# A change to a kernel

A Trainium2 kernel in Tile for eight cores. Each change is traced through the code before it is run; then its result is given, and at the end why.

## The inputs

From the reference program:

~~~python
kernel_name = 'mk_adj_resnorm_d2_adj_r2_9b1f3f'
~~~

The reference program's inputs, by name, type and shape, before any split over the cores:

~~~text
x: bfloat16 [8, 1024, 256]
adj: bfloat16 [1024, 1024]
L0_gnn_W: bfloat16 [256, 256]
L0_gnn_a: bfloat16 [512, 1]
L0_gnn_beta: bfloat16 [1]
L1_gnn_w3_w: bfloat16 [256, 512]
L1_gnn_w3_b: bfloat16 [256]
L1_gnn_u3_w: bfloat16 [256, 256]
L1_gnn_u3_b: bfloat16 [256]
L1_gnn_w4_w: bfloat16 [256, 512]
L1_gnn_w4_b: bfloat16 [256]
L1_gnn_w5_w: bfloat16 [256, 512]
L1_gnn_w5_b: bfloat16 [256]
L1_gnn_u5_w: bfloat16 [256, 256]
L1_gnn_u5_b: bfloat16 [256]
~~~

## The kernel

This version passes the check below.

~~~python
from contextlib import ExitStack
import concourse.bass as bass
import concourse.tile as tile
from concourse import mybir
from concourse.kernels.custom_comms.operand import get_peer_info
from concourse.libnrt import ArmIdentity
from concourse.masks import make_identity
F32 = mybir.dt.float32
BF = mybir.dt.bfloat16
HF = mybir.dt.float16
AF = mybir.ActivationFunctionType
OP = mybir.AluOpType
ET = mybir.EngineType
P = 128
N = 1024
D = 256
T = 8
H = 512
EPS = 1e-5
ATTENTION_ORDER = """
px.0.0 px.0.1 wx xe.0.0 wa.1.0 wa.1.1 xe.0.1 wb.0 wb.1 p2.0 wa.0.0 wa.0.1 cw px.1.0 px.1.1 ps.0 sc.0 xe.1.0 xe.1.1 p2.1 sm.0 s8.0 lh.0 s2.0 lah.0 s8.1 lh.1 s2.1 lah.1 ps.1 sc.1 sm.1 ph.0 hx.0 ph.1 hx.1 pt ph.2 ph.3 hx.2 ato hx.3 lk.1 w4f ms.0 w4e la.1 bet lp.1 lk.2 wm u5f nx.0 xp.0 u3f ms.1 d3f rd.0 u5e bc w5f u3e la.2 dg.0 lp.2 tA.0 nx.1 xp.1 bias lk.3 tB.0 eA.0 ms.2 eB.0 lp.3 atA.0 lk.4 nx.2 atB.0 xp.2 rd.1 m.0 la.3 dg.1 lp.4 lk.5 ms.3 tA.1 eA.1 tB.1 rd.2 x.0 la.4 xm.0 dg.2 es.0 eB.1 nx.3 atA.1 lp.5 bn.0 ag.0 la.5 ve.0 rs.0 atB.1 tA.2 xp.3 lk.6 m.1 rd.3 no.0 xm.1 eA.2 tB.2 x.1 dg.3 atA.2 eB.2 lp.6 ms.4 nx.4 es.1 w5e bn.1 ag.1 d3e atB.2 ve.1 m.2 rs.1 tA.3 ms.5 fa.0.0 eA.3 th.0 fa.0.1 tB.3 x.2 kh.0 xm.2 xp.4 nx.5 es.2 no.1 atA.3 la.6 bn.2 eB.3 rd.4 th.1 ag.2 ve.2 dg.4 xp.5 rs.2 kh.1 atB.3 m.3 xm.3 x.3 tA.4 ms.6 rd.5 nx.6 tB.4 no.2 eA.4 eB.4 lk.7 fa.1.0 dg.5 fa.1.1 es.3 bn.3 la.7 atA.4 atB.4 ag.3 xp.6 tA.5 m.4 lp.7 tB.5 ms.7 x.4 eA.5 fa.2.1 ve.3 rs.3 xm.4 rd.6 nx.7 no.3 fa.2.0 es.4 eB.5 bn.4 xp.7 atA.5 dg.6 atB.5 m.5 tA.6 eA.6 ag.4 tB.6 fa.3.0 ve.4 rd.7 rs.4 no.4 fa.3.1 dg.7 x.5 xm.5 eB.6 tA.7 es.5 bn.5 eA.7 atA.6 ag.5 ve.5 atB.6 th.2 m.6 x.6 rs.5 kh.2 th.3 fa.4.1 tB.7 no.5 xt.6 u.6 eB.7 kh.3 bn.6 atA.7 atB.7 xx.7 ag.6 th.4 fa.5.1 ve.6 fa.4.0 rs.6 va.7 kh.4 ub.7 no.6 th.5 fa.5.0 bn.7 th.6 ag.7 u3c.1 kh.5 kh.6 ve.7 rs.7 no.7 fa.6.1 fa.6.0 th.7 fa.7.0 tb fa.7.1 eaD.0 eaD.1 u3c.0 eaA.0 eaA.1 kh.7
"""
ELU_PE = []
FOLDS = {"w5": lambda nc: nc.scalar.copy, "u5": lambda nc: nc.scalar.copy, "d3": lambda nc: nc.scalar.copy}
XT_ACT = ((1, 0), (0, 1))
S8_ACT = (0, 1)
WARM = 5
SPLIT = 640
LAST_CHUNKS = [(0, 256, 0), (256, 256, 1), (512, 256, 2), (768, 128, 3), (896, 128, 0)]
LAST_ORDER = """
hbT.1 lo.1 lo.0 back.1 back.0 lo.2 bk.1 bk.0 hi.0 u3.0.0 la.0 hi.2 w4.0.0 u3.0.1 u3.2.0 w4.0.1 la.2 r.0.0 w4.2.0 r.0.1 u3.2.1 r.2.0
w4.2.1 d3.0.1 d3.0.0 r.2.1 z.0.1 rh.0.0 d3.2.0 d3.2.1 z.0.0 hbT.0 z.2.1 z.2.0 rh.2.0 hbT.2 rh.0.1 hb.4.0 w5.0.1 rh.2.1 zh.0 u5.0.1
zp.0 w5.0.0 zh.2 u5.0.0 hv.0.1 hv.0.0 zm.0.1 zm.0.0 w5.2.1 ad.0.1 u5.2.1 ad.0.0 hv.2.1 hi.1 tot.0 w5.2.0 zm.2.1 u5.2.0 bn.1 ag.1
hbT.3 u3.1.0 la.1 hv.2.0 w4.1.0 bn.0 r.1.0 zp.2 ag.0 u3.1.1 zm.2.0 w4.1.1 ve.1 ad.2.0 r.1.1 ad.2.1 rh.1.1 rs.1 ve.0 lo.3 rh.1.0
tot.2 nb.1 rs.0 og.1 bn.5 sd.1 d3.1.1 d3.1.0 bn.4 ag.5 z.1.1 ve.5 hi.3 w5.1.0 z.1.0 la.3 rs.5 u5.1.0 og.0 w5.1.1 u5.1.1 sd.0 hi.4
nb.5 u3.4.0 hv.1.0 ag.4 hv.1.1 u3.3.0 zh.1 ve.4 zp.1 u3.3.1 zm.1.0 ad.1.0 rs.4 la.4 w4.3.0 w4.3.1 og.5 zm.1.1 u3.4.1 ad.1.1 w4.4.0
r.3.1 r.3.0 tot.1 w4.4.1 w5.4.0 r.4.0 og.4 bn.2 r.4.1 w5.3.0 rh.3.0 d3.3.0 d3.3.1 ag.2 z.3.1 z.3.0 sd.5 w5.3.1 bn.3 rh.4.1 w5.4.1
rh.4.0 d3.4.1 d3.4.0 rh.3.1 sd.4 ve.2 z.4.1 u5.4.1 u5.4.0 z.4.0 rs.2 ag.3 ve.3 zh.3 rs.3 base.4 nb.3 hv.4.1 og.2 zh.4 u5.3.0 hv.4.0
zm.4.1 u5.3.1 neg.4 hv.3.0 zm.4.0 sd.2 tot.4 zp.3 hv.3.1 zm.3.0 zm.3.1 ad.3.0 og.3 ad.3.1 tot.3 bn.7 ag.7 sd.3 ve.7 rs.7 bn.6 ag.6
ve.6 rs.6 og.7 og.6 sd.7 sd.6
"""
def input_shard_spec():
    return {"x": (("core_a", "core_b", "hbm"), None, None)}
def kernel(tc, ins, outs):
    nc = tc.nc
    x = ins["x"][0]
    adj = ins["adj"]
    out = outs[0]
    groups = [list(range(8))]
    with (
        tc.sbuf_pool(name="const", bufs=1) as cst,
        tc.sbuf_pool(name="state", bufs=1) as st,
        tc.sbuf_pool(name="work", bufs=2) as wk,
        tc.sbuf_pool(name="att", bufs=3) as at,
        tc.sbuf_pool(name="small", bufs=6) as sm,
        tc.psum_pool(name="psb", bufs=2) as psB,
        tc.psum_pool(name="psa", bufs=1) as psA,
        tc.manual_schedule(engines={ET.PE, ET.DVE, ET.Activation, ET.Pool, ET.SP}),
        ExitStack() as stack,
    ):
        x_nat = cst.tile([P, T, D], BF, name="x_nat")
        xr = x.rearrange("(t p) d -> p t d", p=P)
        w_nat = cst.tile([P, 2, D], BF, name="w_nat")
        arow = cst.tile([P, 512], BF, name="arow")
        ga = ins["L0_gnn_a"].rearrange("f o -> o f")
        nc.sync.dma_start(out=x_nat[:, 0:4], in_=xr[:, 0:4])
        nc.sync.dma_start(out=w_nat[:], in_=ins["L0_gnn_W"].rearrange("(k p) f -> p k f", p=P))
        for a in (1, 0):
            nc.sync.dma_start(out=arow[:, a * D:(a + 1) * D], in_=ga[:, a * D:(a + 1) * D].broadcast_to([P, D]))
        nc.sync.dma_start(out=x_nat[:, 4:8], in_=xr[:, 4:8])
        adj_nat = [cst.tile([P, N], BF, name=f"adj{t}") for t in range(T)]
        nc.sync.dma_start(out=adj_nat[0][:], in_=adj[0:P, :])
        beta = cst.tile([P, 1], BF, name="beta")
        nc.sync.dma_start(out=beta[:], in_=ins["L0_gnn_beta"].rearrange("(o f) -> o f", o=1).broadcast_to([P, 1]))
        pid = nc.sync.partition_id()
        adj_own = cst.tile([P, N], BF, name="adj_own")
        nc.sync.dma_start(out=adj_own[:], in_=adj[bass.ds(pid * P, P), :])
        wraw = {}
        for nm, w in (("L1_gnn_w4_w", 512), ("L1_gnn_u3_w", 256), ("L1_gnn_w5_w", 512), ("L1_gnn_u5_w", 256), ("L1_gnn_w3_w", 512)):
            wraw[nm] = cst.tile([P, 2, w], BF, name="raw_" + nm)
        def load_adj(*ts):
            for t in ts:
                nc.sync.dma_start(out=adj_nat[t][:], in_=adj[t * P:(t + 1) * P, :])
        def load_w(*nms):
            for nm in nms:
                nc.sync.dma_start(out=wraw[nm][:], in_=ins[nm].rearrange("(o p) i -> p o i", p=P))
        load_adj(1)
        load_w("L1_gnn_w4_w", "L1_gnn_u3_w")
        load_adj(2)
        load_w("L1_gnn_w5_w", "L1_gnn_u5_w", "L1_gnn_w3_w")
        load_adj(3, 4, 5, 6, 7)
        braw = cst.tile([P, 5, 2], BF, name="braw")
        for k, nm in enumerate(("L1_gnn_w3_b", "L1_gnn_u3_b", "L1_gnn_w4_b", "L1_gnn_w5_b", "L1_gnn_u5_b")):
            nc.sync.dma_start(out=braw[:, k, :], in_=ins[nm].rearrange("(o p) -> p o", p=P))
        ident = cst.tile([P, P], BF, name="ident")
        make_identity(nc, ident[:])
        warm = cst.tile([P, H], BF, name="warm")
        nc.vector.memset(warm[:], 0.0)
        nhalf = cst.tile([P, 4], F32, name="nhalf")
        nc.vector.memset(nhalf[:], -0.5)
        nident = cst.tile([P, P], BF, name="nident")
        nc.vector.tensor_scalar(nident[:], ident[:], -1.0, None, OP.mult)
        betaf = cst.tile([P, 1], F32, name="betaf")
        sig = cst.tile([P, 1], F32, name="sig")
        dgb = cst.tile([P, P], BF, name="dgb")
        bias_r = cst.tile([P, 2], F32, name="bias_r")
        bias_z = cst.tile([P, 2], F32, name="bias_z")
        bias_h = cst.tile([P, 2], F32, name="bias_h")
        adjT_own = cst.tile([P, T, P], BF, name="adjT_own")
        adjT = cst.tile([P, T, T, P], BF, name="adjT")
        wT = {k: cst.tile([P, 2, D], BF, name="wT_" + k) for k in ("w4", "u3", "d3", "w5", "u5")}
        xT = cst.tile([P, 2, N], BF, name="xT")
        hext = cst.tile([P, T, D], BF, name="hext")
        s1 = [cst.tile([P, 4], F32, name=f"s1{c}") for c in range(2)]
        s1_02 = [cst.tile([P, 4], F32, name=f"s1_02{c}") for c in range(2)]
        s2b08 = cst.tile([P, N], HF, name="s2b08")
        s2b02 = cst.tile([P, N], HF, name="s2b02")
        hN = [st.tile([P, T, D], BF, name=f"hN{s}") for s in range(3)]
        hT = [st.tile([P, 2, N], BF, name=f"hT{s}") for s in range(3)]
        every = [st.tile([P, 8, D], BF, name=f"every{t}") for t in range(T)]
        wp = psB.tile([P, H], F32, tag="hp", name="wp")
        for q in range(WARM):
            nc.tensor.matmul(wp[:], warm[:, 0:P], warm[:], start=True, stop=True)
        wa = [cst.tile([P, 2], F32, name=f"wa{a}") for a in range(2)]
        wa1 = cst.tile([P, 2], BF, name="wa1")
        wa2b = [cst.tile([P, P], BF, name=f"wa2b{k}") for k in range(2)]
        pxs, p2s, s1p, es = {}, {}, {}, {}
        def half_cols(c):
            return slice(c * H, (c + 1) * H)
        def w_times_a(a, k):
            scr = wk.tile([P, D], F32, name="scr")
            nc.vector.tensor_tensor_reduce(scr[:], w_nat[:, k, :], arow[:, a * D:(a + 1) * D], 1.0, 0.0, OP.mult, OP.add, wa[a][:, k:k + 1])
        def spread_wa(k):
            nc.vector.tensor_copy(wa2b[k][:], wa[1][:, k:k + 1].broadcast_to([P, P]))
        def keep_wa1():
            nc.vector.tensor_copy(wa1[:], wa[0][:])
        def turn_x(c, k):
            px = pxs[c, k] = psB.tile([P, H], BF, tag=("tr", "hp")[c], name="px")
            for q in range(4):
                nc.tensor.transpose(px[:, q * P:(q + 1) * P], x_nat[:, 4 * c + q, k * P:(k + 1) * P], ident[:])
        def keep_x(c, k):
            (nc.scalar.copy if XT_ACT[c][k] else nc.vector.tensor_copy)(xT[:, k, half_cols(c)], pxs[c, k][:])
        def sum2(c):
            p2s[c] = psA.tile([P, H], F32, tag=f"acc{c}0", name="p2")
            for k in range(2):
                nc.tensor.matmul(p2s[c][:], wa2b[k][:], xT[:, k, half_cols(c)], start=k == 0, stop=k == 1)
        def sum1(c):
            s1p[c] = psA.tile([P, 4], F32, tag=f"acc{c}1", name="ps1")
            for t in range(4):
                for k in range(2):
                    nc.tensor.matmul(s1p[c][:, t:t + 1], xT[:, k, (4 * c + t) * P:(4 * c + t + 1) * P], wa1[:, k:k + 1], start=k == 0, stop=k == 1)
        def keep_s1(c):
            nc.vector.tensor_copy(s1[c][:], s1p[c][:])
        def fifth_s1(c):
            nc.vector.tensor_scalar(s1_02[c][:], s1[c][:], 0.2, None, OP.mult)
        def keep_08(c):
            if S8_ACT[c]:
                nc.scalar.mul(s2b08[:, half_cols(c)], p2s[c][:], 0.8)
            else:
                nc.vector.tensor_scalar(s2b08[:, half_cols(c)], p2s[c][:], 0.8, None, OP.mult)
        def keep_02(c):
            nc.vector.tensor_scalar(s2b02[:, half_cols(c)], s2b08[:, half_cols(c)], 0.25, None, OP.mult)
        def lh(c):
            if not c:
                es[0] = at.tile([P, N], HF, name="lk")
            nc.vector.tensor_scalar(es[0][:, half_cols(c)], s2b08[:, half_cols(c)], s1[0][:, 0:1], s1_02[0][:, 0:1], OP.add, OP.max)
        def lah(c):
            nc.vector.tensor_tensor(es[0][:, half_cols(c)], es[0][:, half_cols(c)], s2b02[:, half_cols(c)], OP.add)
        def warm_one():
            wp = psB.tile([P, H], F32, tag="hp", name="wp")
            nc.tensor.matmul(wp[:], warm[:, 0:P], warm[:], start=True, stop=True)
        xw = {}
        def x_times_w(i):
            xw[i] = psA.tile([P, 2, D], F32, tag=("acc01", "acc11", "acc00", "acc10")[i], name="ph")
            for q in range(2):
                for k in range(2):
                    nc.tensor.matmul(xw[i][:, q, :], xT[:, k, (2 * i + q) * P:(2 * i + q + 1) * P], w_nat[:, k, :], start=k == 0, stop=k == 1)
        def keep_xw(i):
            nc.scalar.copy(hext[:, 2 * i:2 * i + 2, :], xw[i][:])
        own = {}
        def turn_adj():
            own["pt"] = psB.tile([P, T, P], BF, tag="tr", name="pt")
            for mt in range(T):
                nc.tensor.transpose(own["pt"][:, mt, :], adj_own[:, mt * P:(mt + 1) * P], ident[:])
        def keep_adj():
            nc.scalar.copy(adjT_own[:], own["pt"][:])
        agc = ExitStack()
        adj_cc = agc.enter_context(tc.collective(replica_groups=groups, shared_outs=[adjT[:]], sems=1))
        def send_adj():
            own["inc"] = adj_cc.remote_dma_broadcast_einops(adjT[:], adjT_own[:], remote_sem=adj_cc.sems[0], repeat="R p t n -> S p R t n")
        def await_adj():
            adj_cc.wait_inc(adj_cc.sems[0], own["inc"], acquire=[adjT[:]])
            agc.close()
        spec = {
            "w4": [("L1_gnn_w4_w", 0, 1), ("L1_gnn_w4_w", 1, 1)],
            "u3": [("L1_gnn_u3_w", 0, 1)],
            "w5": [("L1_gnn_w5_w", 0, 1), ("L1_gnn_w5_w", 1, 1)],
            "u5": [("L1_gnn_u5_w", 0, 1)],
            "d3": [("L1_gnn_w3_w", 0, 1), ("L1_gnn_w3_w", 1, 1), ("L1_gnn_w4_w", 0, -1), ("L1_gnn_w4_w", 1, -1)],
        }
        folded = {}
        def weights(key, slot):
            pw = (psB if slot in ("tr", "hp") else psA).tile([P, 2, D], F32, tag=slot, name="pw")
            terms = spec[key]
            for ik in range(2):
                for o in range(2):
                    for q, (nm, half, sg) in enumerate(terms):
                        nc.tensor.matmul(pw[:, ik, o * P:(o + 1) * P], wraw[nm][:, o, half * D + ik * P:half * D + (ik + 1) * P],
                                         ident[:] if sg > 0 else nident[:], start=q == 0, stop=q == len(terms) - 1)
            folded[key] = pw
        def keep_weights(key, copy):
            copy(wT[key][:], folded.pop(key)[:])
        pes, dens, rdens, dgs, ptrs, peTs, hps, parts, lns, pht = ({} for _ in range(10))
        def lk(t):
            es[t] = at.tile([P, N], HF, name="lk")
            nc.vector.tensor_scalar(es[t][:], s2b08[:], s1[t // 4][:, t % 4:t % 4 + 1], s1_02[t // 4][:, t % 4:t % 4 + 1], OP.add, OP.max)
        def la(t):
            nc.vector.tensor_tensor(es[t][:, 0:SPLIT], es[t][:, 0:SPLIT], s2b02[:, 0:SPLIT], OP.add)
        def lp(t):
            nc.gpsimd.tensor_tensor(es[t][:, SPLIT:N], es[t][:, SPLIT:N], s2b02[:, SPLIT:N], OP.add)
        def ms(t):
            e = at.tile([P, N], F32, name="e", bufs=2)
            mx = sm.tile([P, 1], F32, name="mx")
            nc.vector.tensor_tensor_reduce(e[:], es[t][:], adj_nat[t][:], 1.0, -3.0e38, OP.mult, OP.max, mx[:])
            es[t] = (e, mx)
        def nx(t):
            nmx = sm.tile([P, 1], F32, name="nmx")
            nc.gpsimd.tensor_scalar(nmx[:], es[t][1][:], -1.0, None, OP.mult)
            es[t] = (es[t][0], nmx)
        def xp(t):
            pes[t] = at.tile([P, N], BF, name="pe")
            dens[t] = sm.tile([P, 1], F32, name="den")
            nc.scalar.activation(pes[t][:], es[t][0][:], AF.Exp, bias=es[t][1][:], accum_out=dens[t][:])
        def rd(t):
            rdens[t] = sm.tile([P, 1], F32, name="rden")
            nc.vector.reciprocal(rdens[t][:], dens[t][:])
        def dg(t):
            dgs[t] = at.tile([P, P], BF, name="dg")
            nc.vector.tensor_scalar(dgs[t][:], ident[:], rdens[t][:], None, OP.mult)
        def turn(t, c):
            p = ptrs[t, c] = psB.tile([P, 4, P], F32, tag="tr", name="ptr")
            for j in range(4):
                own_block = 4 * c + j == t
                nc.tensor.matmul(p[:, j, :], pes[t][:, (4 * c + j) * P:(4 * c + j + 1) * P], dgs[t][:], start=True, stop=not own_block)
                if own_block:
                    nc.tensor.matmul(p[:, j, :], ident[:], dgb[:], start=False, stop=True)
        def keep_turn(t, c):
            if t not in peTs:
                peTs[t] = at.tile([P, T, P], BF, name="peT")
            nc.scalar.copy(peTs[t][:, 4 * c:4 * c + 4, :], ptrs[t, c][:])
        def attend(t, c):
            if not c:
                hps[t] = psB.tile([P, D], F32, tag="hp", name="hp")
            for j in range(4 * c, 4 * c + 4):
                nc.tensor.matmul(hps[t][:], peTs[t][:, j, :], hext[:, j, :], start=j == 0, stop=j == T - 1)
        def m_(t):
            m = at.tile([P, D], BF, name="m")
            nc.scalar.activation(m[:], hps[t][:], AF.Relu, scale=-1.0)
            parts[t] = {"m": m}
        def x_(t):
            ex = at.tile([P, D], BF, name="ex")
            nc.scalar.activation(ex[:], parts[t]["m"][:], AF.Exp, scale=-1.0)
            parts[t]["ex"] = ex
        def xx(t):
            ex = at.tile([P, D], BF, name="ex")
            nc.scalar.activation(ex[:], hps[t][:], AF.Exp)
            parts[t] = {"ex": ex}
        def xt(t):
            xt = at.tile([P, D], BF, name="xm")
            nc.gpsimd.tensor_tensor(xt[:], parts[t]["ex"][:], x_nat[:, t, :], OP.add)
            parts[t]["xt"] = xt
        def u_(t):
            u = at.tile([P, D], F32, name="u")
            nc.vector.scalar_tensor_tensor(u[:], hps[t][:], 0.0, parts[t]["xt"][:], OP.max, OP.add)
            hps[t] = u
        def va(t):
            parts[t]["va"] = at.tile([P, D], F32, name="va")
            nc.vector.scalar_tensor_tensor(parts[t]["va"][:], hps[t][:], 0.0, x_nat[:, t, :], OP.max, OP.add)
        def ub(t):
            u = at.tile([P, D], F32, name="u")
            nc.vector.scalar_tensor_tensor(u[:], parts[t]["ex"][:], 1.0, parts[t]["va"][:], OP.min, OP.add)
            hps[t] = u
        def xm(t):
            xm = at.tile([P, D], BF, name="xm")
            nc.gpsimd.tensor_tensor(xm[:], x_nat[:, t, :], parts[t]["m"][:], OP.add)
            parts[t]["xm"] = xm
        def es_(t):
            p = parts[t]
            add = [p["m"][:], p["ex"][:], x_nat[:, t, :]] if t in ELU_PE else [p["xm"][:], p["ex"][:]]
            for q, a in enumerate(add):
                nc.tensor.matmul(hps[t][:], ident[:], a, start=False, stop=q == len(add) - 1, skip_group_check=True)
        def bn0(t):
            lns[t] = sm.tile([P, 6], F32, name="bn")
            nc.vector.bn_stats(lns[t][:], hps[t][:])
        def ag0(t):
            ag = sm.tile([P, 2], F32, name="ag")
            nc.vector.bn_aggr(ag[:], lns[t][:])
            lns[t] = {"ag": ag}
        def ve0(t):
            lns[t]["ve"] = sm.tile([P, 1], F32, name="ve")
            nc.gpsimd.tensor_scalar(lns[t]["ve"][:], lns[t]["ag"][:, 1:2], EPS, None, OP.add)
        def rs0(t):
            lns[t]["rs"] = sm.tile([P, 1], F32, name="rs")
            nc.gpsimd.tensor_tensor(lns[t]["rs"][:], lns[t]["ve"][:], nhalf[:, 0:1], OP.pow)
        def nb0(t):
            lns[t]["nb"] = sm.tile([P, 1], F32, name="nb")
            nc.gpsimd.tensor_scalar(lns[t]["nb"][:], lns[t]["ag"][:, 0:1], lns[t]["rs"][:], -1.0, OP.mult, OP.mult)
        def no(t):
            ln = lns[t]
            if "nb" in ln:
                nc.scalar.activation(hN[0][:, t, :], hps[t][:], AF.Identity, bias=ln["nb"][:], scale=ln["rs"][:])
            else:
                nc.vector.tensor_scalar(hN[0][:, t, :], hps[t][:], ln["ag"][:, 0:1], ln["rs"][:], OP.subtract, OP.mult)
        def th(t):
            pht[t] = psB.tile([P, 2, P], BF, tag="tr", name="phT")
            for k in range(2):
                nc.tensor.transpose(pht[t][:, k, :], hN[0][:, t, k * P:(k + 1) * P], ident[:])
        def kh(t):
            nc.vector.tensor_copy(hT[0][:, :, t * P:(t + 1) * P], pht[t][:])
        acc = []
        def fa(t, c):
            if "acc" not in own:
                own["acc"] = True
                await_adj()
                acc.extend(new_acc(psA))
            for k in range(2):
                adj_mm(nc, acc, hN[0], adjT, t, k, c)
        def warm_pe():
            wp = psB.tile([P, H], F32, tag="hp", name="wp")
            for q in range(4):
                nc.tensor.matmul(wp[:], warm[:, 0:P], warm[:], start=True, stop=True)
        def biases():
            nc.gpsimd.tensor_tensor(bias_z[:], braw[:, 0, :], braw[:, 1, :], OP.add)
            nc.gpsimd.tensor_tensor(bias_r[:], braw[:, 2, :], braw[:, 1, :], OP.add)
            nc.gpsimd.tensor_tensor(bias_h[:], braw[:, 3, :], braw[:, 4, :], OP.add)
        def beta_diag():
            nc.gpsimd.tensor_copy(betaf[:], beta[:])
            nc.gpsimd.tensor_scalar(dgb[:], ident[:], betaf[:], None, OP.mult)
        fs = [slice(f * P, (f + 1) * P) for f in range(2)]
        class Chunk:
            def __init__(self, s, n0, w, a=None):
                self.s, self.n0, self.w, self.a = s, n0, w, a
                self.ns = slice(n0, n0 + w)
                self.nt, self.t0 = w // P, n0 // P
                self.pr = [None, None]
            def tiles(self, nm):
                w = self.w
                return [psB.tile([P, w], F32, tag=("tr", "hp")[f], name=f"{nm}{f}")[:] for f in range(2)]
            def mm(self, dst, key, src, start, stop, f):
                for k in range(2):
                    nc.tensor.matmul(dst[f], wT[key][:, k, fs[f]], src[k], start=start and k == 0, stop=stop and k == 1, skip_group_check=True)
            def u3(self):
                for f in range(2):
                    self.u3_half(f)
            def u3_half(self, f):
                self.h = [hT[self.s][:, k, self.ns] for k in range(2)]
                self.pr[f] = psB.tile([P, self.w], F32, tag=("tr", "hp")[f], name=f"pr{f}")[:]
                self.mm(self.pr, "u3", self.h, True, False, f)
            def reset(self):
                self.reset_r()
                self.reset_h()
            def reset_r(self):
                w = self.w
                self.r, self.z, self.rh, self.hv, self.zh = (wk.tile([P, 2, H], BF, tag=nm, name=nm)[:, :, 0:w] for nm in ("r", "z", "rh", "hv", "zh"))
                for f in range(2):
                    self.mm(self.pr, "w4", self.a, False, True, f)
                    nc.scalar.activation(self.r[:, f, :], self.pr[f], AF.Sigmoid, bias=bias_r[:, f:f + 1])
                    nc.vector.tensor_tensor(self.rh[:, f, :], self.r[:, f, :], self.h[f], OP.mult)
            def reset_h(self):
                self.ph = self.tiles("ph")
                for f in range(2):
                    self.mm(self.ph, "w5", self.a, True, False, f)
            def update(self):
                self.gates()
                hfull = hT[self.s][:, :, self.ns]
                nc.vector.tensor_tensor(self.zh, self.z, hfull, OP.mult)
                nc.vector.tensor_tensor(self.zh, hfull, self.zh, OP.subtract)
            def gates(self):
                for f in range(2):
                    self.mm(self.pr, "d3", self.a, False, True, f)
                    nc.scalar.activation(self.z[:, f, :], self.pr[f], AF.Sigmoid, bias=bias_z[:, f:f + 1])
            def candidate(self):
                for f in range(2):
                    self.mm(self.ph, "u5", [self.rh[:, k, :] for k in range(2)], False, True, f)
                    nc.scalar.activation(self.hv[:, f, :], self.ph[f], AF.Tanh, bias=bias_h[:, f:f + 1])
            def new_h(self):
                self.candidate()
                self.hn = hT[self.s + 1][:, :, self.ns]
                for f in range(2):
                    nc.vector.tensor_tensor(self.hv[:, f, :], self.z[:, f, :], self.hv[:, f, :], OP.mult)
                    nc.vector.tensor_tensor(self.hn[:, f, :], self.hv[:, f, :], self.zh[:, f, :], OP.add)
            def last_h(self):
                self.candidate()
                self.hn = hT[self.s + 1][:, :, self.ns]
                part = lambda x, f: x[:, f, :]
                for f in range(2):
                    nc.vector.tensor_tensor(part(self.zh, f), part(self.z, f), self.h[f], OP.mult)
                    (nc.vector if f else nc.gpsimd).tensor_tensor(part(self.zh, f), self.h[f], part(self.zh, f), OP.subtract)
                for f in range(2):
                    nc.vector.tensor_tensor(part(self.hv, f), part(self.z, f), part(self.hv, f), OP.mult)
                for f in range(2):
                    nc.vector.tensor_tensor(part(self.hn, f), part(self.hv, f), part(self.zh, f), OP.add)
            def back(self, pool, tag):
                pn = pool.tile([P, self.nt, D], BF, tag=tag, name="pn")
                for k in range(2):
                    for q in range(self.nt):
                        nc.tensor.transpose(pn[:, q, k * P:(k + 1) * P], self.hn[:, k, q * P:(q + 1) * P], ident[:])
                nc.vector.tensor_copy(hN[self.s + 1][:, self.t0:self.t0 + self.nt, :], pn[:])
        def new_aT():
            return [[wk.tile([P, H], BF, tag=f"aT{k}{c}", name=f"aT{k}{c}") for c in range(2)] for k in range(2)]
        aT = new_aT()
        c0 = Chunk(0, 0, H)
        att_ops = {
            "pt": turn_adj, "ato": keep_adj, "bc": send_adj, "wm": warm_pe, "bias": biases, "bet": beta_diag, "px": turn_x, "xe": keep_x, "wa": w_times_a, "wb": spread_wa, "cw": keep_wa1, "p2": sum2, "ps": sum1, "sc": keep_s1, "sm": fifth_s1, "s8": keep_08, "s2": keep_02,
            "lh": lh, "lah": lah, "wx": warm_one, "xx": xx, "xt": xt, "u": u_, "va": va, "ub": ub, "ph": x_times_w, "hx": keep_xw,
            "lk": lk, "la": la, "lp": lp, "ms": ms, "nx": nx, "xp": xp, "rd": rd, "dg": dg, "m": m_, "x": x_, "xm": xm, "es": es_, "bn": bn0, "ag": ag0,
            "ve": ve0, "rs": rs0, "nb": nb0, "no": no, "th": th, "kh": kh, "fa": fa,
            "tA": lambda t: turn(t, 0), "tB": lambda t: turn(t, 1), "eA": lambda t: keep_turn(t, 0), "eB": lambda t: keep_turn(t, 1),
            "atA": lambda t: attend(t, 0), "atB": lambda t: attend(t, 1),
            "w4f": lambda: weights("w4", "tr"), "u3f": lambda: weights("u3", "hp"), "w5f": lambda: weights("w5", "acc01"),
            "u5f": lambda: weights("u5", "acc11"), "d3f": lambda: weights("d3", "acc00"),
            "w4e": lambda: keep_weights("w4", nc.scalar.copy), "u3e": lambda: keep_weights("u3", nc.scalar.copy),
            "w5e": lambda: keep_weights("w5", FOLDS["w5"](nc)), "u5e": lambda: keep_weights("u5", FOLDS["u5"](nc)), "d3e": lambda: keep_weights("d3", FOLDS["d3"](nc)),
            "eaA": lambda c: nc.scalar.copy(aT[0][c][:], acc[0][c][:]), "eaD": lambda c: nc.vector.tensor_copy(aT[1][c][:], acc[1][c][:]),
            "tb": lambda: nc.scalar.activation(sig[:], nhalf[:, 0:1], AF.Sigmoid), "u3c": c0.u3_half,
        }
        for op in ATTENTION_ORDER.split():
            nm, *at_ = op.split(".")
            att_ops[nm](*(int(q) for q in at_))
        for s in range(2):
            if s:
                c0 = Chunk(s, 0, H)
                c0.u3()
            c1 = Chunk(s, H, H)
            c0.a, c1.a = ([aT[k][c][:] for k in range(2)] for c in range(2))
            c0.reset()
            c0.update()
            c0.new_h()
            c1.u3()
            c1.reset()
            c0.back(psA, "acc10")
            if s:
                c1.gates()
                c1.last_h()
            else:
                c1.update()
                c1.new_h()
            if s == 0:
                acc = new_acc(psA)
                for t in range(3):
                    for k in range(2):
                        for c in range(2):
                            adj_mm(nc, acc, hN[1], adjT, t, k, c)
                c1.back(psB, "tr")
                for k in range(2):
                    for c in range(2):
                        adj_mm(nc, acc, hN[1], adjT, 3, k, c)
                aT = new_aT()
                for c in range(2):
                    for t in range(4, 8):
                        for k in range(2):
                            adj_mm(nc, acc, hN[1], adjT, t, k, c)
                    evac(nc, aT, acc, c)
        cc = stack.enter_context(tc.collective(replica_groups=groups, shared_outs=[e[:, 1:8] for e in every], sems=T + 1))
        halves = lambda t: t[:].rearrange("p t d -> p (t d)").rearrange("p (k n) -> p k n", k=2)
        hbT, aT = halves(x_nat), halves(hext)
        hb = st.tile([P, 3, D], BF, name="hb")
        two = [adj_nat[2 * q:2 * q + 2] for q in range(4)]
        la, bk, lnorm, ogs = {}, {}, {}, {}
        class Cols:
            def __init__(self, n0, w, slot):
                self.n0, self.w, self.slot, self.j, self.nt, self.t0 = n0, w, slot, n0 // 256, w // P, n0 // P
                self.ns = ns = slice(n0, n0 + w)
                self.ls = slice(n0 % 256, n0 % 256 + w)
                self.a = [aT[:, k, ns] for k in range(2)]
                self.h = [hT[2][:, k, ns] for k in range(2)]
                self.r, self.z, self.rh, self.hv = ([two[q][f][:, ns] for f in range(2)] for q in range(4))
                self.zh = [xT[:, f, ns] for f in range(2)]
                self.psum = {}
            def bank(self, nm, f):
                p = self.psum
                if (nm, f) not in p:
                    if self.w > P:
                        p[nm, f] = psB.tile([P, self.w], F32, tag=("tr", "hp")[f], name=nm)[:]
                    else:
                        t = psB.tile([P, 2, self.w], F32, tag={"pr": "tr", "ph": "hp"}[nm], name=nm)
                        p[nm, 0], p[nm, 1] = t[:, 0, :], t[:, 1, :]
                        p[nm] = f
                return p[nm, f]
            def mm(self, nm, key, src, f, first=False, last=False):
                dst = self.bank(nm, f)
                for k in range(2):
                    nc.tensor.matmul(dst, wT[key][:, k, fs[f]], src[k], start=first and k == 0 and self.psum.get(nm, f) == f, stop=last and k == 1, skip_group_check=True)
            def hi(self):
                last_adj(self.j, range(4, 8), self.ns, self.ls)
            def la(self):
                nc.scalar.copy(aT[:, :, self.ns], la[self.j][:, :, self.ls])
            def u3(self, f):
                self.mm("pr", "u3", self.h, f, first=True)
            def w4(self, f):
                self.mm("pr", "w4", self.a, f, last=True)
            def r_(self, f):
                nc.scalar.activation(self.r[f], self.bank("pr", f), AF.Sigmoid, bias=bias_r[:, f:f + 1])
            def rh_(self, f):
                nc.vector.tensor_tensor(self.rh[f], self.r[f], self.h[f], OP.mult)
            def w5(self, f):
                self.mm("ph", "w5", self.a, f, first=True)
            def d3(self, f):
                self.mm("pr", "d3", self.a, f, last=True)
            def z_(self, f):
                nc.scalar.activation(self.z[f], self.bank("pr", f), AF.Sigmoid, bias=bias_z[:, f:f + 1])
            def u5(self, f):
                self.mm("ph", "u5", self.rh, f, last=True)
            def hv_(self, f):
                nc.scalar.activation(self.hv[f], self.bank("ph", f), AF.Tanh, bias=bias_h[:, f:f + 1])
            def hbT(self):
                nc.gpsimd.tensor_tensor(hbT[:, :, self.ns], hT[0][:, :, self.ns], hT[2][:, :, self.ns], OP.add)
            def hb(self, q):
                t = self.t0 + q
                nc.gpsimd.tensor_tensor(hb[:, t - 5, :], hN[0][:, t, :], hN[2][:, t, :], OP.add)
            def zh_(self):
                z = [two[1][f][:, self.ns] for f in range(2)]
                for f in range(2):
                    nc.vector.tensor_tensor(self.zh[f], z[f], self.h[f], OP.mult)
            def zp(self):
                zh = xT[:, :, self.ns]
                nc.vector.tensor_tensor(zh, hbT[:, :, self.ns], zh, OP.subtract)
            def zm(self, f):
                nc.vector.tensor_tensor(self.hv[f], self.z[f], self.hv[f], OP.mult)
            def ad(self, f):
                nc.vector.tensor_tensor(self.zh[f], self.zh[f], self.hv[f], OP.add)
                self.turned = self.zh
            def rows(self):
                self.pn = psA.tile([P, self.nt, D], F32, tag=slots[self.slot], name="pnl")
            def base(self):
                self.rows()
                for q in range(self.nt):
                    nc.tensor.matmul(self.pn[:, q, :], ident[:], hb[:, self.t0 + q - 5, :], start=q == 0, stop=False, skip_group_check=True)
                self.turned = self.hv
            def turn(self, src, by, alone):
                for q in range(self.nt):
                    for k in range(2):
                        nc.tensor.matmul(self.pn[:, q, k * P:(k + 1) * P], src[k][:, q * P:(q + 1) * P], by[:], start=alone, stop=k == 1, skip_group_check=True)
            def neg(self):
                self.turn(self.zh, nident, False)
            def tot(self):
                alone = self.turned is self.zh
                if alone:
                    self.rows()
                self.turn(self.turned, ident, alone)
                for q in range(self.nt):
                    lnorm[self.t0 + q] = {"pn": self.pn[:, q, :]}
        chunks = [Cols(*c) for c in LAST_CHUNKS]
        def last_adj(j, ts, ns, ls):
            if j not in la:
                la[j] = psA.tile([P, 2, 256], F32, tag=slots[j], name="la")
            for k in range(2):
                for t in ts:
                    nc.tensor.matmul(la[j][:, k, ls], hN[2][:, t, k * P:(k + 1) * P], adjT[:, ns.start // P:ns.stop // P, t, :],
                                     start=t == 0 and k == 0, stop=t == T - 1, skip_group_check=True)
        def back(i):
            bk[i] = psB.tile([P, 2, D], BF, tag=("tr", "hp")[i], name="bk")
            for q in range(2):
                for k in range(2):
                    nc.tensor.transpose(bk[i][:, q, k * P:(k + 1) * P], hT[2][:, k, (4 + 2 * i + q) * P:(5 + 2 * i + q) * P], ident[:])
        def keep_back(i):
            (nc.scalar.copy if i else nc.vector.tensor_copy)(hN[2][:, 4 + 2 * i:6 + 2 * i, :], bk[i][:])
        def bn(t):
            b = sm.tile([P, 6], F32, name="bnl")
            nc.vector.bn_stats(b[:], lnorm[t]["pn"])
            lnorm[t]["bn"] = b
        def ag(t):
            lnorm[t]["ag"] = sm.tile([P, 1, 2], F32, name="agl")
            nc.vector.bn_aggr(lnorm[t]["ag"][:, 0, :], lnorm[t]["bn"][:])
        def ve(t):
            lnorm[t]["ve"] = sm.tile([P, 1], F32, name="vel")
            nc.gpsimd.tensor_scalar(lnorm[t]["ve"][:], lnorm[t]["ag"][:, 0, 1:2], EPS, None, OP.add)
        def rs(t):
            lnorm[t]["rs"] = sm.tile([P, 1], F32, name="rsl")
            nc.gpsimd.tensor_tensor(lnorm[t]["rs"][:], lnorm[t]["ve"][:], nhalf[:, 0:1], OP.pow)
        def nb(t):
            lnorm[t]["nb"] = sm.tile([P, 1], F32, name="nbl")
            nc.gpsimd.tensor_scalar(lnorm[t]["nb"][:], lnorm[t]["ag"][:, 0, 0:1], lnorm[t]["rs"][:], -1.0, OP.mult, OP.mult)
        def og(t):
            ln = lnorm[t]
            ogs[t] = every[t][:, 0, :]
            if "nb" in ln:
                nc.scalar.activation(ogs[t], ln["pn"], AF.Identity, bias=ln["nb"][:], scale=ln["rs"][:])
            else:
                nc.vector.tensor_scalar(ogs[t], ln["pn"], ln["ag"][:, 0, 0:1], ln["rs"][:], OP.subtract, OP.mult)
        def sd(t):
            gather(tc, nc, cc, t, every[t])
            with tc.If(pid == 0):
                nc.sync.dma_start(out=out[:, t * P:(t + 1) * P, :].rearrange("b p d -> p b d"), in_=every[t][:])
        slots = ["acc00", "acc10", "acc01", "acc11"]
        tile_ops = {"bn": bn, "ag": ag, "ve": ve, "rs": rs, "nb": nb, "og": og, "sd": sd, "back": back, "bk": keep_back}
        for op in LAST_ORDER.split():
            nm, *at_ = op.split(".")
            at_ = [int(q) for q in at_]
            if nm == "lo":
                ns = slice(at_[0] * 256, at_[0] * 256 + 256)
                last_adj(at_[0], range(4), ns, slice(0, 256))
            elif nm in tile_ops:
                tile_ops[nm](*at_)
            else:
                c = chunks[at_[0]]
                getattr(c, nm if nm in ("hi", "la", "u3", "w4", "w5", "d3", "u5", "hbT", "hb", "zp", "zm", "ad", "base", "neg", "tot") else nm + "_")(*at_[1:])
        sends_done(tc, cc, every)
def new_acc(psA):
    return [[psA.tile([P, H], F32, tag=f"acc{k}{c}", name=f"acc{k}{c}") for c in range(2)] for k in range(2)]
def gather(tc, nc, cc, ci, ev):
    arms = [ArmIdentity(k, n=128) for k in range(128)]
    at = {a.logical: a for a in arms}
    def route(a):
        return get_peer_info(a.pa, at[a.logical - a.logical % 8].pa)
    for arm in tc.SwitchCoreId([ET.Pool], n=128):
        rank = arm.logical % 8
        if rank:
            to = route(arm)
            cc.remote_dma(ev[:, rank], ev[:, 0], remote_sem=cc.sems[ci], local_sem=cc.sems[T], pid=to.peer_pid, routing_id=to.peer_routing_id, dma_engine_mask=to.peer_dma_mask)
        else:
            total = sum(bin(route(at[arm.logical + r]).peer_dma_mask).count("1") for r in range(1, 8))
            cc.wait_entry_barrier(synchronizes=[ev[:, 1:8]])
            cc.wait_inc(cc.sems[ci], total, acquire=[ev[:, 1:8]])
def sends_done(tc, cc, every):
    arms = [ArmIdentity(k, n=128) for k in range(128)]
    at = {a.logical: a for a in arms}
    for arm in tc.SwitchCoreId([ET.Pool], n=128):
        if arm.logical % 8:
            mask = get_peer_info(arm.pa, at[arm.logical - arm.logical % 8].pa).peer_dma_mask
            cc.wait_inc(cc.sems[T], T * bin(mask).count("1"), acquire_for_writing=[e[:, 0] for e in every], block_collective=True)
def adj_mm(nc, acc, hn, adjT, t, k, c):
    nc.tensor.matmul(acc[k][c][:], hn[:, t, k * P:(k + 1) * P], adjT[:, 4 * c:4 * c + 4, t, :], start=t == 0, stop=t == T - 1)
def evac(nc, aT, acc, c):
    nc.scalar.copy(aT[0][c][:], acc[0][c][:])
    nc.vector.tensor_copy(aT[1][c][:], acc[1][c][:])
def rstd(nc, sm, srcs, ag, nhalf):
    n = len(srcs)
    bn = sm.tile([P, n, 6], F32, tag=f"bn{n}", name="bn")
    for q, src in enumerate(srcs):
        nc.vector.bn_stats(bn[:, q, :], src)
        nc.vector.bn_aggr(ag[:, q, :], bn[:, q, :])
    return rsqrt(nc, sm, ag, nhalf)
def rsqrt(nc, sm, ag, nhalf):
    n = ag.shape[1]
    ve = sm.tile([P, n], F32, tag=f"ve{n}", name="ve")
    nc.gpsimd.tensor_scalar(ve[:], ag[:, :, 1], EPS, None, OP.add)
    rs = sm.tile([P, n], F32, tag=f"rs{n}", name="rs")
    nc.gpsimd.tensor_tensor(rs[:], ve[:], nhalf[:, 0:n], OP.pow)
    return rs
~~~

## The check

Each version is built for the chip and then run in the instruction-level simulator with its race detector on. The run must end, and the outputs must be finite and agree with the reference within bounds. A version can fail by a data race, a semaphore race, a deadlock, NaN or inf, wrong values, a read of memory that it has not written, or a refusal by the build. The simulator fills memory that was never written with NaN and refuses most reads of bytes that still belong to an earlier tile. Tile gives a tile its slot at its first write; tiles of one tag take their slots in the order in which the code first writes them, while other ready work may be reordered; a deadlock over slots is found when the kernel is built.

## Change 1, to the kernel above

~~~diff
--- before.py
+++ after.py
@@ -18,7 +18,17 @@
 H = 512
 EPS = 1e-5
 ATTENTION_ORDER = """
-px.0.0 px.0.1 wx xe.0.0 wa.1.0 wa.1.1 xe.0.1 wb.0 wb.1 p2.0 wa.0.0 wa.0.1 cw px.1.0 px.1.1 ps.0 sc.0 xe.1.0 xe.1.1 p2.1 sm.0 s8.0 lh.0 s2.0 lah.0 s8.1 lh.1 s2.1 lah.1 ps.1 sc.1 sm.1 ph.0 hx.0 ph.1 hx.1 pt ph.2 ph.3 hx.2 ato hx.3 lk.1 w4f ms.0 w4e la.1 bet lp.1 lk.2 wm u5f nx.0 xp.0 u3f ms.1 d3f rd.0 u5e bc w5f u3e la.2 dg.0 lp.2 tA.0 nx.1 xp.1 bias lk.3 tB.0 eA.0 ms.2 eB.0 lp.3 atA.0 lk.4 nx.2 atB.0 xp.2 rd.1 m.0 la.3 dg.1 lp.4 lk.5 ms.3 tA.1 eA.1 tB.1 rd.2 x.0 la.4 xm.0 dg.2 es.0 eB.1 nx.3 atA.1 lp.5 bn.0 ag.0 la.5 ve.0 rs.0 atB.1 tA.2 xp.3 lk.6 m.1 rd.3 no.0 xm.1 eA.2 tB.2 x.1 dg.3 atA.2 eB.2 lp.6 ms.4 nx.4 es.1 w5e bn.1 ag.1 d3e atB.2 ve.1 m.2 rs.1 tA.3 ms.5 fa.0.0 eA.3 th.0 fa.0.1 tB.3 x.2 kh.0 xm.2 xp.4 nx.5 es.2 no.1 atA.3 la.6 bn.2 eB.3 rd.4 th.1 ag.2 ve.2 dg.4 xp.5 rs.2 kh.1 atB.3 m.3 xm.3 x.3 tA.4 ms.6 rd.5 nx.6 tB.4 no.2 eA.4 eB.4 lk.7 fa.1.0 dg.5 fa.1.1 es.3 bn.3 la.7 atA.4 atB.4 ag.3 xp.6 tA.5 m.4 lp.7 tB.5 ms.7 x.4 eA.5 fa.2.1 ve.3 rs.3 xm.4 rd.6 nx.7 no.3 fa.2.0 es.4 eB.5 bn.4 xp.7 atA.5 dg.6 atB.5 m.5 tA.6 eA.6 ag.4 tB.6 fa.3.0 ve.4 rd.7 rs.4 no.4 fa.3.1 dg.7 x.5 xm.5 eB.6 tA.7 es.5 bn.5 eA.7 atA.6 ag.5 ve.5 atB.6 th.2 m.6 x.6 rs.5 kh.2 th.3 fa.4.1 tB.7 no.5 xt.6 u.6 eB.7 kh.3 bn.6 atA.7 atB.7 xx.7 ag.6 th.4 fa.5.1 ve.6 fa.4.0 rs.6 va.7 kh.4 ub.7 no.6 th.5 fa.5.0 bn.7 th.6 ag.7 u3c.1 kh.5 kh.6 ve.7 rs.7 no.7 fa.6.1 fa.6.0 th.7 fa.7.0 tb fa.7.1 eaD.0 eaD.1 u3c.0 eaA.0 eaA.1 kh.7
+px.0.1 xe.0.1 bet wa.0.0 wa.0.1 wa.1.1 px.0.0 px.1.1 px.1.0 xe.0.0 cw wa.1.0 wb.1 wb.0 xe.1.1 xe.1.0 ps.0 p2.0 sc.0 p2.1 sm.0 ps.1 s8.0 sc.1
+s2.0 ph.0 lh.0 pt s8.1 ph.1 ph.3 lh.1 w4f ph.2 u3f s2.1 lah.0 lah.1 hx.0 ato hx.1 lk.1 ms.0 bc hx.3 w4e sm.1 w5f u5f la.1 lk.2 lp.1 hx.2 nx.0
+lp.2 ms.1 xp.0 w5e rd.0 wx la.2 nx.1 dg.0 u5e lk.3 ms.2 xp.1 rd.1 tA.0 lp.3 lk.4 dg.1 nx.2 eA.0 tB.0 la.3 u3e d3f atA.0 eB.0 lk.5 lp.4 xp.2
+ms.3 rd.2 atB.0 tA.1 m.0 eA.1 lp.5 la.4 tB.1 atA.1 x.0 dg.2 eB.1 nx.3 lk.6 xp.3 ms.4 xt.0 rd.3 atB.1 u.0 lp.6 tA.2 m.1 la.5 tB.2 bn.0 dg.3
+eA.2 nx.4 atA.2 x.1 ag.0 tA.3 eB.2 xt.1 atB.2 xp.4 ve.0 ms.5 rd.4 rs.0 tB.3 u.1 eA.3 dg.4 d3e nb.0 bn.1 nx.5 no.0 la.6 ag.1 atA.3 m.2 ve.1
+rs.1 tA.4 eB.3 lk.7 ms.6 fa.0.1 fa.0.0 x.2 th.0 atB.3 xt.2 u.2 nx.6 eA.4 xp.5 tB.4 no.1 eB.4 m.3 xp.6 bn.2 atA.4 fa.1.0 rd.5 ag.2 lp.7 ve.2
+rs.2 dg.5 nb.2 atB.4 kh.0 la.7 no.2 bias x.3 fa.1.1 xt.3 ms.7 tA.5 m.4 eA.5 tB.5 rd.6 fa.2.1 x.4 dg.6 u.3 nx.7 xt.4 bn.3 eB.5 ag.3 fa.2.0 u.4
+tA.6 ve.3 rs.3 atA.5 eA.6 th.1 bn.4 ag.4 no.3 atB.5 ve.4 atA.6 rs.4 xp.7 tB.6 xx.5 fa.3.1 nb.4 kh.1 va.5 rd.7 fa.3.0 eB.6 dg.7 tA.7 ub.5
+atB.6 eA.7 bn.5 ag.5 ve.5 tB.7 xx.6 th.2 va.6 ub.6 bn.6 no.4 eB.7 rs.5 atA.7 fa.4.0 th.3 kh.2 atB.7 th.4 fa.4.1 xx.7 ag.6 no.5 fa.5.1 ve.6
+kh.3 fa.5.0 tb u3c.1 va.7 rs.6 ub.7 bn.7 ag.7 th.5 no.6 ve.7 kh.4 fa.6.1 kh.5 rs.7 th.6 no.7 kh.6 fa.6.0 fa.7.0 eaA.0 th.7 u3c.0 eaD.0 fa.7.1
+kh.7 eaA.1 eaD.1
 """
 ELU_PE = []
 FOLDS = {"w5": lambda nc: nc.scalar.copy, "u5": lambda nc: nc.scalar.copy, "d3": lambda nc: nc.scalar.copy}
@@ -121,7 +131,7 @@
         wp = psB.tile([P, H], F32, tag="hp", name="wp")
         for q in range(WARM):
             nc.tensor.matmul(wp[:], warm[:, 0:P], warm[:], start=True, stop=True)
-        wa = [cst.tile([P, 2], F32, name=f"wa{a}") for a in range(2)]
+        wa = [cst.tile([P, 2], F32, name=f"wa_{a}") for a in range(2)]
         wa1 = cst.tile([P, 2], BF, name="wa1")
         wa2b = [cst.tile([P, P], BF, name=f"wa2b{k}") for k in range(2)]
         pxs, p2s, s1p, es = {}, {}, {}, {}
~~~

### Trace

1. Hunk 1 replaces the whole `ATTENTION_ORDER` string. It reorders the attention phase on PE, DVE, ACT and Pool. It drops `wm`, every `xm` and `es`, and `nb`-less paths for some tiles; it adds `xt`/`u` for tiles 0 to 4, `xx`/`va`/`ub` for 5 and 6 (7 had them), and `nb.0`, `nb.2`, `nb.4`. It touches tags tr, hp, acc00..acc11, lk, e, pe, peT, dg, m, ex, xm, u, va and the small tags. Hunk 2 renames the two `wa` tiles from `wa0`, `wa1` to `wa_0`, `wa_1` in the bufs=1 pool.

2. Rename. Before, `wa[1]` and the separate `wa1 = cst.tile([P, 2], BF, name="wa1")` bore one name, so with default tags they would share one slot. The new order runs `wa.1.1`, then `cw` (writes `wa1`), then `wa.1.0`, `wb.1`, `wb.0` (read `wa[1]`). Would a shared slot close a cycle? It would, since `cw` would wait for `wb.0` behind it on DVE; the distinct names `wa_1` and `wa1` remove it. Growth is one tiny tile.

3. Prologue values. `cw` copies both columns of `wa[0]`; `wa.0.0` and `wa.0.1` precede it. `wb.1` and `wb.0` follow `wa.1.1` and `wa.1.0`. `ps.0` reads `wa1` and xT half 0, after `xe.0.1` and `xe.0.0`. `p2.1` and `ps.1` come after `xe.1.1` and `xe.1.0`. `bet` comes early on Pool, needing only `ident` and the beta load, both issued above. `lh.0` follows `sm.0` and `s8.0`; `lh.1` follows `s8.1`; `lah.1` follows `s2.1`. `sm.1` precedes `lk.4`, the first reader of `s1_02[1]`. All producers stand first.

4. acc tags. acc01: `ps.0`, freed by `sc.0`, then `ph.0`, freed by `hx.0`, then `w5f`, freed by `w5e`, then `fa`. acc11: `ps.1`/`sc.1`, `ph.1`/`hx.1`, `u5f`/`u5e`. acc00: `p2.0`/`s8.0`, `ph.2`/`hx.2`, `d3f`/`d3e`. acc10: `p2.1`/`s8.1`, `ph.3`/`hx.3`. `d3e` stands just before `nb.0`, and the first `fa.0.1` is later. Each free precedes the next first write.

5. Tag tr, two slots. px.0.1, px.0.0, pt, w4f, tA.0, tB.0 and so on. pt needs `xe.0.1`; w4f needs `xe.0.0`; tA.0 needs `ato`; tB.0 needs `w4e`; all earlier. The odd piece is `th.0`, whose reader `kh.0` is far away. Can the held slot block? Sequence, if the two slots go strictly in turn: tA.4, th.0 (takes tB.3's slot, after `eB.3`), tB.4 (tA.4's slot, after `eA.4`), then tA.5 needs `kh.0`, which stands before `ms.7 tA.5`. tB.5 needs `eB.4`: earlier. tA.6 needs `eA.5`, th.1 needs `eB.5`, tB.6 needs `eA.6`, tA.7 needs `kh.1` (before `va.5`, so before tA.7), tB.7 needs `eB.6`, th.2 needs `eA.7`, th.3 needs `eB.7`, th.4 needs `kh.2`, th.5 needs `kh.3`, th.6 needs `kh.4`, th.7 needs `kh.5`, `u3c.0` needs `kh.6`. All precede.

6. wp, px.1.1, px.1.0, u3f, wx, hps0..hps7, u3c.1. u3f needs `xe.1.1`; wx needs `xe.1.0`; hps0 (`atA.0`) reuses wx, never read; hps1 needs `u3e`, which stands two places before `atA.0` with `d3f` between; hps2 needs `u.0`, hps3 `u.1`, hps4 `u.2`, hps5 `u.3`, hps6 `u.4`, hps7 `va.5`, u3c.1 `va.6`. Reading the string: `u.1 eA.3 ... atA.3`, `u.2 nx.6 ... atA.4`, `u.3 ... atA.5`, `u.4 tA.6 ... atA.6`, `va.5 ... atA.7`, `va.6 ub.6 ... u3c.1`. No free lies after its user. Dropping `wm` removes only a warm-up tile.

7. Softmax tags. lk has 3 slots: lk.3 after `ms.0`, lk.4 after `ms.1`, lk.5 after `ms.2`, lk.6 after `ms.3`, lk.7 after `ms.4`. e has 2: ms.2 after `xp.0`, ms.5 after `xp.3`, ms.6 after `xp.4`, ms.7 after `xp.5`. Each `ms.t` has `la.t` and `lp.t` before it: for t=6 `la.6 ag.1 ... ms.6`, for t=7 `lp.7 ... la.7 ... ms.7`. pe and dg: xp.5 after `tB.2`, xp.6 after `tB.3`, xp.7 after `tB.4`; dg.7 after `tB.4`. peT: eA.7 after `atB.4`. Every `tA.t` follows `dg.t`.

8. New ELU path. `x_` leaves `ex` = exp(-relu(-h)) = exp(min(h,0)); `xt` adds `x_nat[:, t, :]`; `u_` forms max(h,0) + xt. That is elu + 1 + x. Does the extra 1 shift the answer? The old sum of relu(-h), h, ex and x is the same max(h,0)+ex+x, and the layer norm subtracts a mean anyway. `xx`/`va`/`ub` gives min(exp h, 1) + max(h,0) + x, equal in value. `u_` reads only one PSUM input, within the Trainium skill's PSUM limit for VectorE; `xt` runs on GpSimd with SBUF operands only.

9. Tag u is held until `no`. u.3 needs `no.0`, u.4 `no.1`, ub.5 `no.2`, ub.6 `no.3`, ub.7 `no.4`. The string has `no.0 la.6`, `no.1 eB.4`, `no.2 bias`, `no.3 atB.5`, and `bn.6 no.4` ahead of `ub.7`. ex: x.3 after `xt.0`, xx.7 after `xt.4`. xm: xt.3 after `u.0`, xt.4 after `u.1`. m: m.4 after `x.1`. va has three users in three slots. Small tags have six slots: ag.6 needs `no.0`, ag.7 needs `no.1`, rs.7 `no.1`; closed.

10. `nb` in attention. `nb0` computes mean × rstd × -1; it follows `rs.0`, `rs.2`, `rs.4` and precedes the matching `no`. `no` then takes the ACT branch, Identity with scale rs and bias nb: rs·u − mean·rs, the same normalisation. SBUF grows by six [P, 1] slots only.

11. Accumulation of `fa`. For c=1 the order is 0.1, 1.1, 2.1, 3.1, 4.1, 5.1, 6.1, 7.1; for c=0 it is 0.0, 1.0 ... 7.0. So `start=t == 0` is first and `stop=t == T - 1` last in each bank, and each acc tile has its own bank. Each fa.t follows `no.t`: `no.5 fa.5.1`, `no.6 ... fa.6.1`, `no.7 kh.6 fa.6.0 fa.7.0`. `eaA.0`/`eaD.0` follow fa.7.0; `eaA.1`/`eaD.1` follow fa.7.1.

12. Collective. `bc` now stands ahead of `lp.1` on Pool, after `ato`, whose inputs are `pt` and `adj_own`. `ato` waits on ACT behind `hx.0` and on no Pool work after `bc`. `await_adj` still comes at the first `fa`, after every core's `bc`. No crossing wait appears.

13. Hand-off. `u3c.1` reads hT columns 0 to 511, written by `kh.0` to `kh.3`, all earlier. All five folded weights, `bias` (before `u3c`) and all eight `kh` are present for the GRU code.

14. Every traced dependency points backward in issue order, so no slot cycle appears, and the arithmetic is unchanged apart from bf16 rounding placement. The riskiest access is tA.5, if it comes on the slot kept by `th.0`; `kh.0` ahead of `ms.7 tA.5` closes it. The `wa1` name clash is closed by `name=f"wa_{a}"`. The forecast is a pass.

Verdict before the run: it passes the check (chance of passing: 93 in 100).

### Result

The version passed the check.

## Why change 1 passed

A near version deadlocked:

~~~text
concourse.bass_interp.DeadlockException: Deadlock detected!
Tile wa1_217 (needed by I-257, InstTensorCopy from kernel.py::146) is waiting for a slot of tag 'wa1' (without tag= or offset=, a tile's tag is its name) of pool 'const' (bufs=1); all of that tag's slots are held by wa1_216.
If the tiles on a line above must be live at the same time, raise bufs= for their tag or give some of them another tag.
Core 0, ins I-259, InstCustomDveAnt from kernel.py::142 deadlocked waiting for instruction I-257, InstTensorCopy from kernel.py::146 to start in instruction I-259
[cut]
~~~

From that version to this one:

~~~diff
--- before.py
+++ after.py
@@ -132,5 +132,5 @@
         for q in range(WARM):
             nc.tensor.matmul(wp[:], warm[:, 0:P], warm[:], start=True, stop=True)
-        wa = [cst.tile([P, 2], F32, name=f"wa{a}") for a in range(2)]
+        wa = [cst.tile([P, 2], F32, name=f"wa_{a}") for a in range(2)]
         wa1 = cst.tile([P, 2], BF, name="wa1")
         wa2b = [cst.tile([P, P], BF, name=f"wa2b{k}") for k in range(2)]
~~~

The place most open to breakage is the pair of tags in pool `const` with `bufs=1`. The new order puts `cw` between `wa.1.1` and `wa.1.0`. `cw` runs `nc.vector.tensor_copy(wa1[:], wa[0][:])`, the first write of `wa1 = cst.tile([P, 2], BF, name="wa1")`. `wa.1.0`, `wb.1` and `wb.0` still use `wa[1]` afterwards.

With `name=f"wa{a}"`, `wa[1]` is also named `wa1`, and a tile without a tag takes its name as tag. Both tiles then want the one slot: `cw` waits for the release of `wa[1]`, which needs a later write of `wa[1]`, and that write stands behind `cw` on the hand-scheduled Vector queue.

The near version's message says exactly this: `wa1_217` waits for the slot of tag `wa1`, "held by wa1_216", and I-259 waits for I-257 to start. The only line that differs, `name=f"wa_{a}"`, gives `wa[1]` a tag of its own, so `cw` needs no release.

The passing kernel before the change had the same clash, but there the order `wa.1.0 wa.1.1 ... wb.0 wb.1 ... cw` finished with `wa[1]` before `cw`. The rule, one tag sharing `bufs` slots with the name as default tag, comes from the message.

On a chip. No chip run of this version is shown, and a pass in the simulator leaves that open.

The trace in hindsight. The forecast was right. Step 2 decided it: the rename frees `cw` from `wa[1]`. Step 7 is false in "Each `ms.t` has `la.t` and `lp.t` before it" for t=0: the order has no `la.0` or `lp.0`, and `lah.0` and `lah.1` do that work ahead of `ms.0`. Its "pe and dg: xp.5 after `tB.2`" does not list dg.5, which follows `tB.2` too, so nothing breaks. Step 9 is false in "ag.6 needs `no.0`": with `nb.0` in the order, `no.0` reads `nb` and `rs`, not `ag`, so the last reader of tile 0's `ag` is `nb.0`, which stands earlier still. Its "va has three users in three slots" holds: `va.5`, `va.6`, `va.7`. Step 10's "six [P, 1] slots" matches `bufs=6` for the new tag `nb`, though its "only" leaves out the `const` slot that step 2 counts. None of these slips changes what its step concludes. The pass settles, for the simulator, the doubts over the slot `th.0` holds and the early `bc`.

To carry over. When a reordering moves the first write of a tile in a `bufs=1` pool, check whether another tile has the same default tag through its formatted name, and whether its last use still comes earlier in the queue.
